# Re-timing of the pair/product pipeline, the split-off row sum, and the fold and x0 slots in the two-layer CIN tower

A Trainium2 kernel in raw Bass, reviewed for correctness before it was run.

## The reference

~~~python
import numpy as np
import jax
import jax.numpy as jnp
def _softmax(x, axis=-1):
    return jax.nn.softmax(x, axis=axis)
def _gelu(x):
    return jax.nn.gelu(x, approximate=True)
def _silu(x):
    return jax.nn.silu(x)
def _sigmoid(x):
    return jax.nn.sigmoid(x)
def _layernorm(x, axis=-1, eps=1e-05):
    m = jnp.mean(x, axis=axis, keepdims=True)
    v = jnp.var(x, axis=axis, keepdims=True)
    return (x - m) / jnp.sqrt(v + eps)
def _scatter_add(tgt, idx, src, axis=0):
    return tgt.at[idx].add(src)
def _segment_sum(src, seg, n):
    return jax.ops.segment_sum(src, seg, n)
kernel_name = 'mk_dlrm_tower_d1_rec_r8_28813f'
def setup_inputs(seed: int=0):
    np.random.seed(seed)
    _w = jnp.asarray
    def _rec_inputs():
        import jax
        import jax.numpy as jnp
        _tk = jax.random.key(seed)
        dense_ctx = jax.random.normal(jax.random.fold_in(_tk, 190), (512, 16), jnp.float32)
        ids = jnp.stack([jax.random.randint(jax.random.fold_in(_tk, 200 + f), (512,), 0, v, jnp.int32) for f, v in enumerate([125000, 1250, 12500, 12500, 12500, 12500, 1250, 1250, 125000, 1000, 1250, 1250, 1000, 125000, 125000, 125000, 1250, 1250, 125000, 125000, 1250, 12500, 1000, 12500, 12500, 1250, 1000, 1000, 1000, 1250, 1000, 1000])], axis=1)
        tbl_0 = 0.05 * jax.random.normal(jax.random.fold_in(_tk, 500 + 0), (125000, 32), jnp.float32)
        tbl_1 = 0.05 * jax.random.normal(jax.random.fold_in(_tk, 500 + 1), (1250, 32), jnp.float32)
        tbl_2 = 0.05 * jax.random.normal(jax.random.fold_in(_tk, 500 + 2), (12500, 32), jnp.float32)
        tbl_3 = 0.05 * jax.random.normal(jax.random.fold_in(_tk, 500 + 3), (12500, 32), jnp.float32)
        tbl_4 = 0.05 * jax.random.normal(jax.random.fold_in(_tk, 500 + 4), (12500, 32), jnp.float32)
        tbl_5 = 0.05 * jax.random.normal(jax.random.fold_in(_tk, 500 + 5), (12500, 32), jnp.float32)
        tbl_6 = 0.05 * jax.random.normal(jax.random.fold_in(_tk, 500 + 6), (1250, 32), jnp.float32)
        tbl_7 = 0.05 * jax.random.normal(jax.random.fold_in(_tk, 500 + 7), (1250, 32), jnp.float32)
        tbl_8 = 0.05 * jax.random.normal(jax.random.fold_in(_tk, 500 + 8), (125000, 32), jnp.float32)
        tbl_9 = 0.05 * jax.random.normal(jax.random.fold_in(_tk, 500 + 9), (1000, 32), jnp.float32)
        tbl_10 = 0.05 * jax.random.normal(jax.random.fold_in(_tk, 500 + 10), (1250, 32), jnp.float32)
        tbl_11 = 0.05 * jax.random.normal(jax.random.fold_in(_tk, 500 + 11), (1250, 32), jnp.float32)
        tbl_12 = 0.05 * jax.random.normal(jax.random.fold_in(_tk, 500 + 12), (1000, 32), jnp.float32)
        tbl_13 = 0.05 * jax.random.normal(jax.random.fold_in(_tk, 500 + 13), (125000, 32), jnp.float32)
        tbl_14 = 0.05 * jax.random.normal(jax.random.fold_in(_tk, 500 + 14), (125000, 32), jnp.float32)
        tbl_15 = 0.05 * jax.random.normal(jax.random.fold_in(_tk, 500 + 15), (125000, 32), jnp.float32)
        tbl_16 = 0.05 * jax.random.normal(jax.random.fold_in(_tk, 500 + 16), (1250, 32), jnp.float32)
        tbl_17 = 0.05 * jax.random.normal(jax.random.fold_in(_tk, 500 + 17), (1250, 32), jnp.float32)
        tbl_18 = 0.05 * jax.random.normal(jax.random.fold_in(_tk, 500 + 18), (125000, 32), jnp.float32)
        tbl_19 = 0.05 * jax.random.normal(jax.random.fold_in(_tk, 500 + 19), (125000, 32), jnp.float32)
        tbl_20 = 0.05 * jax.random.normal(jax.random.fold_in(_tk, 500 + 20), (1250, 32), jnp.float32)
        tbl_21 = 0.05 * jax.random.normal(jax.random.fold_in(_tk, 500 + 21), (12500, 32), jnp.float32)
        tbl_22 = 0.05 * jax.random.normal(jax.random.fold_in(_tk, 500 + 22), (1000, 32), jnp.float32)
        tbl_23 = 0.05 * jax.random.normal(jax.random.fold_in(_tk, 500 + 23), (12500, 32), jnp.float32)
        tbl_24 = 0.05 * jax.random.normal(jax.random.fold_in(_tk, 500 + 24), (12500, 32), jnp.float32)
        tbl_25 = 0.05 * jax.random.normal(jax.random.fold_in(_tk, 500 + 25), (1250, 32), jnp.float32)
        tbl_26 = 0.05 * jax.random.normal(jax.random.fold_in(_tk, 500 + 26), (1000, 32), jnp.float32)
        tbl_27 = 0.05 * jax.random.normal(jax.random.fold_in(_tk, 500 + 27), (1000, 32), jnp.float32)
        tbl_28 = 0.05 * jax.random.normal(jax.random.fold_in(_tk, 500 + 28), (1000, 32), jnp.float32)
        tbl_29 = 0.05 * jax.random.normal(jax.random.fold_in(_tk, 500 + 29), (1250, 32), jnp.float32)
        tbl_30 = 0.05 * jax.random.normal(jax.random.fold_in(_tk, 500 + 30), (1000, 32), jnp.float32)
        tbl_31 = 0.05 * jax.random.normal(jax.random.fold_in(_tk, 500 + 31), (1000, 32), jnp.float32)
        _rk = jax.random.fold_in(_tk, 7)
        W_top1 = 0.0606339 * jax.random.normal(jax.random.fold_in(_tk, 801), (272, 512), jnp.float32)
        W_top2 = 0.0441942 * jax.random.normal(jax.random.fold_in(_tk, 802), (512, 256), jnp.float32)
        W_top3 = 0.0625 * jax.random.normal(jax.random.fold_in(_tk, 803), (256, 1), jnp.float32)
        b_top1 = jnp.zeros((512,), jnp.float32)
        b_top2 = jnp.zeros((256,), jnp.float32)
        return (dense_ctx, ids, tbl_0, tbl_1, tbl_2, tbl_3, tbl_4, tbl_5, tbl_6, tbl_7, tbl_8, tbl_9, tbl_10, tbl_11, tbl_12, tbl_13, tbl_14, tbl_15, tbl_16, tbl_17, tbl_18, tbl_19, tbl_20, tbl_21, tbl_22, tbl_23, tbl_24, tbl_25, tbl_26, tbl_27, tbl_28, tbl_29, tbl_30, tbl_31, W_top1, b_top1, W_top2, b_top2, W_top3)
    dense_ctx, ids, tbl_0, tbl_1, tbl_2, tbl_3, tbl_4, tbl_5, tbl_6, tbl_7, tbl_8, tbl_9, tbl_10, tbl_11, tbl_12, tbl_13, tbl_14, tbl_15, tbl_16, tbl_17, tbl_18, tbl_19, tbl_20, tbl_21, tbl_22, tbl_23, tbl_24, tbl_25, tbl_26, tbl_27, tbl_28, tbl_29, tbl_30, tbl_31, W_top1, b_top1, W_top2, b_top2, W_top3 = _rec_inputs()
    def _L0_rec_setup():
        import jax, jax.numpy as jnp
        import numpy as np
        B, F, D = (512, 32, 32)
        LAYER_SIZE = [128, 128]
        def _cin_forward(inputs, filters):
            x0 = inputs
            prev = inputs
            outs = []
            for W in filters:
                z = jnp.einsum('bhd,bmd->bhmd', x0, prev)
                b, h, m, d = z.shape
                z = z.reshape(b, h * m, d)
                cur = jnp.einsum('bpd,pn->bnd', z, W[0])
                cur = jax.nn.relu(cur)
                prev = cur
                outs.append(cur)
            result = jnp.concatenate(outs, axis=1)
            return jnp.sum(result, axis=-1)
        key = jax.random.key(seed)
        k1, k2, k3 = jax.random.split(key, 3)
        inputs = jax.random.normal(k1, (B, F, D), dtype=jnp.float32)
        field_nums = [F] + LAYER_SIZE
        filter_0 = jax.random.normal(k2, (1, field_nums[0] * field_nums[0], field_nums[1]), dtype=jnp.float32) * 0.05
        filter_1 = jax.random.normal(k3, (1, field_nums[0] * field_nums[1], field_nums[2]), dtype=jnp.float32) * 0.05
        return {'inputs': inputs, 'filter_0': filter_0, 'filter_1': filter_1}
    _L0_rec_all = _L0_rec_setup()
    _L0_rec_in = {k: v for k, v in _L0_rec_all.items() if k in ('filter_0', 'filter_1')}
    del _L0_rec_all
    return {'dense_ctx': dense_ctx, 'ids': ids, 'tbl_0': tbl_0, 'tbl_1': tbl_1, 'tbl_2': tbl_2, 'tbl_3': tbl_3, 'tbl_4': tbl_4, 'tbl_5': tbl_5, 'tbl_6': tbl_6, 'tbl_7': tbl_7, 'tbl_8': tbl_8, 'tbl_9': tbl_9, 'tbl_10': tbl_10, 'tbl_11': tbl_11, 'tbl_12': tbl_12, 'tbl_13': tbl_13, 'tbl_14': tbl_14, 'tbl_15': tbl_15, 'tbl_16': tbl_16, 'tbl_17': tbl_17, 'tbl_18': tbl_18, 'tbl_19': tbl_19, 'tbl_20': tbl_20, 'tbl_21': tbl_21, 'tbl_22': tbl_22, 'tbl_23': tbl_23, 'tbl_24': tbl_24, 'tbl_25': tbl_25, 'tbl_26': tbl_26, 'tbl_27': tbl_27, 'tbl_28': tbl_28, 'tbl_29': tbl_29, 'tbl_30': tbl_30, 'tbl_31': tbl_31, 'W_top1': W_top1, 'b_top1': b_top1, 'W_top2': W_top2, 'b_top2': b_top2, 'W_top3': W_top3, 'L0_rec_filter_0': _L0_rec_in['filter_0'], 'L0_rec_filter_1': _L0_rec_in['filter_1']}
def reference(dense_ctx, ids, tbl_0, tbl_1, tbl_2, tbl_3, tbl_4, tbl_5, tbl_6, tbl_7, tbl_8, tbl_9, tbl_10, tbl_11, tbl_12, tbl_13, tbl_14, tbl_15, tbl_16, tbl_17, tbl_18, tbl_19, tbl_20, tbl_21, tbl_22, tbl_23, tbl_24, tbl_25, tbl_26, tbl_27, tbl_28, tbl_29, tbl_30, tbl_31, W_top1, b_top1, W_top2, b_top2, W_top3, L0_rec_filter_0, L0_rec_filter_1):
    import jax
    import jax.numpy as jnp
    def _L0_rec_ref(inputs, filter_0, filter_1):
        import jax, jax.numpy as jnp
        import numpy as np
        B, F, D = (512, 32, 32)
        LAYER_SIZE = [128, 128]
        def _cin_forward(inputs, filters):
            x0 = inputs
            prev = inputs
            outs = []
            for W in filters:
                z = jnp.einsum('bhd,bmd->bhmd', x0, prev)
                b, h, m, d = z.shape
                z = z.reshape(b, h * m, d)
                cur = jnp.einsum('bpd,pn->bnd', z, W[0])
                cur = jax.nn.relu(cur)
                prev = cur
                outs.append(cur)
            result = jnp.concatenate(outs, axis=1)
            return jnp.sum(result, axis=-1)
        return _cin_forward(inputs, (filter_0, filter_1))
    e = jnp.stack([tbl_0[ids[:, 0]], tbl_1[ids[:, 1]], tbl_2[ids[:, 2]], tbl_3[ids[:, 3]], tbl_4[ids[:, 4]], tbl_5[ids[:, 5]], tbl_6[ids[:, 6]], tbl_7[ids[:, 7]], tbl_8[ids[:, 8]], tbl_9[ids[:, 9]], tbl_10[ids[:, 10]], tbl_11[ids[:, 11]], tbl_12[ids[:, 12]], tbl_13[ids[:, 13]], tbl_14[ids[:, 14]], tbl_15[ids[:, 15]], tbl_16[ids[:, 16]], tbl_17[ids[:, 17]], tbl_18[ids[:, 18]], tbl_19[ids[:, 19]], tbl_20[ids[:, 20]], tbl_21[ids[:, 21]], tbl_22[ids[:, 22]], tbl_23[ids[:, 23]], tbl_24[ids[:, 24]], tbl_25[ids[:, 25]], tbl_26[ids[:, 26]], tbl_27[ids[:, 27]], tbl_28[ids[:, 28]], tbl_29[ids[:, 29]], tbl_30[ids[:, 30]], tbl_31[ids[:, 31]]], axis=1)
    z = _L0_rec_ref(e, L0_rec_filter_0, L0_rec_filter_1)
    z = z.reshape(z.shape[0], -1)
    h = jnp.concatenate([z, dense_ctx], axis=1)
    h = jnp.maximum(h @ W_top1 + b_top1, 0.0)
    h = jnp.maximum(h @ W_top2 + b_top2, 0.0)
    y = h @ W_top3
    return y
_drawn_inputs = setup_inputs
def setup_inputs(seed=0):
    import zlib
    import numpy as np
    out = dict(_drawn_inputs(seed))
    spreads = {'b_top1': (0.0, 0.446), 'b_top2': (0.0, 0.432)}
    factors = {'tbl_0': 5.965,
     'tbl_1': 5.947,
     'tbl_2': 6.225,
     'tbl_3': 6.167,
     'tbl_4': 6.127,
     'tbl_5': 5.935,
     'tbl_6': 6.407,
     'tbl_7': 6.16,
     'tbl_8': 6.054,
     'tbl_9': 6.237,
     'tbl_10': 6.054,
     'tbl_11': 6.005,
     'tbl_12': 5.876,
     'tbl_13': 5.636,
     'tbl_14': 6.067,
     'tbl_15': 6.033,
     'tbl_16': 6.167,
     'tbl_17': 5.793,
     'tbl_18': 5.944,
     'tbl_19': 6.348,
     'tbl_20': 5.824,
     'tbl_21': 5.998,
     'tbl_22': 6.138,
     'tbl_23': 5.684,
     'tbl_24': 6.014,
     'tbl_25': 6.185,
     'tbl_26': 5.808,
     'tbl_27': 6.257,
     'tbl_28': 6.252,
     'tbl_29': 6.417,
     'tbl_30': 6.376,
     'tbl_31': 6.322,
     'L0_rec_filter_1': 8.0}
    for name, (base, spread) in spreads.items():
        noise = np.random.default_rng([zlib.crc32(name.encode()), seed]).standard_normal(out[name].shape)
        drawn = base * np.exp(spread * noise) if base else spread * noise
        out[name] = jnp.asarray(drawn.astype(out[name].dtype))
    for name, factor in factors.items():
        out[name] = (out[name] * factor).astype(out[name].dtype)
    return out
~~~

## The kernel before

This version passed the check below.

~~~python
from contextlib import ExitStack
import concourse.bass as bass
from concourse import mybir
FP32 = mybir.dt.float32
FP32R = mybir.dt.float32r
INT32 = mybir.dt.int32
ALU = mybir.AluOpType
ACT = mybir.ActivationFunctionType
B, F, D = 512, 32, 32
N1 = N2 = 128
DENSE, H1, H2 = 16, 512, 256
P = 128
BLOCKS = B // P
DC = 4
COLS = DC * P
CPB = D // DC
CHUNKS = BLOCKS * CPB
HG = COLS // N2
GROUPS = F // HG
EACH = GROUPS // 2
SLOTS = DC * GROUPS
SHIFTS = F // 2
COPIES = P // F
UNROLL = 2
CPAIRS = DC // 2
TREE = 3
TOTALS = 4
DVE_PAIR = {3: 0, 7: 1, 11: 2, 15: 3, 19: 4}
DVE_LOW16, DVE_LOW = 15, 27
PE_PRODUCT = {12: 1, 17: 0, 19: 2, 22: 3, 24: 4}
PRODUCT_ORDER = [1, 0, 2, 3, 4]
ACT_X0, ACT_HIGH16, ACT_HIGH = 1, 9, 25
ACT_TURN, PE_TURN, ACT_TURNED = 4, 8, 12
STEPS = 5
def dlrm_tower(nc, ids, tables, w0_ab, w0_ba, w0_half, w1, w_top1, b_top1, w_top2, b_top2, w_top3, dense_t,
               identity, parity, x0_dram, out):
    ctx = ExitStack()
    with ctx:
        def sb(name, shape, dt=FP32):
            return ctx.enter_context(nc.sbuf_tensor(name, shape, dt))
        def sem(name):
            return ctx.enter_context(nc.semaphore(name))
        ident = sb("ident", [P, P])
        ids_sb = sb("ids_sb", [P, BLOCKS, F], INT32)
        ids_next = sb("ids_next", [P, F], INT32)
        rows_next = sb("rows_next", [P, F, D])
        rows = sb("rows", [P, BLOCKS, F, D])
        x0 = [sb(f"x0_{i}", [P, F, DC]) for i in range(2)]
        turn_in = sb("turn_in", [P, DC * F])
        turned = sb("turned", [P, P])
        x4 = [sb(f"x4_{i}", [P, COLS]) for i in range(2)]
        shifts = [sb(f"shifts_{i}", [P, STEPS, COLS]) for i in range(2)]
        pair = [sb(f"pair_{i}", [P, COLS]) for i in range(3)]
        pair16 = sb("pair16", [P, COLS])
        pair16_hl = sb("pair16_hl", [P, COLS], FP32R)
        w0_sb = sb("w0_sb", [P, STEPS - 1, N1])
        w0_t = sb("w0_t", [P, STEPS - 1, N1])
        w0_half_sb = sb("w0_half_sb", [P, N1])
        w0_half_r = sb("w0_half_r", [P, N1], FP32R)
        w0_half_hl = sb("w0_half_hl", [P, N1], FP32R)
        parity_sb = sb("parity_sb", [P, 2])
        w1_sb = sb("w1_sb", [P, F, N2])
        w1_high = sb("w1_high", [P, F * N2], FP32R)
        w1_low = sb("w1_low", [P, F * N2], FP32R)
        cur_high = [sb(f"cur_high_{i}", [P, COLS], FP32R) for i in range(2)]
        cur_low = [sb(f"cur_low_{i}", [P, COLS], FP32R) for i in range(2)]
        sum1 = sb("sum1", [P, BLOCKS, DC, P])
        acc = sb("acc", [P, 4, 2, N2])
        parts = [[sb(f"parts_{i}{j}", [P, EACH * HG * N2]) for j in range(2)] for i in range(2)]
        half = sb("half", [P, 1024 + 512])
        left = [sb(f"left_{i}", [P, 2, 2, N2]) for i in range(TOTALS)]
        total = sb("total", [P, 2, N2])
        sum2 = sb("sum2", [P, BLOCKS, 2, N2])
        z2_rows = sb("z2_rows", [P, BLOCKS, N2])
        wt1 = sb("wt1", [P, 2, H1])
        wt1_dense = sb("wt1_dense", [DENSE, H1])
        wt2 = sb("wt2", [P, H1 // P, H2])
        wt3 = sb("wt3", [P, H2 // P])
        bt1 = sb("bt1", [P, H1 // P])
        bt2 = sb("bt2", [P, H2 // P])
        dense_sb = sb("dense_sb", [DENSE, B])
        z1 = sb("z1", [P, B])
        z1_half = sb("z1_half", [P, BLOCKS, 2, P])
        z2 = sb("z2", [P, B])
        free = w1_sb[:].rearrange("p h n -> p (h n)")
        a1 = free[:, 0:H1 // P * B].rearrange("p (k b) -> p k b", b=B)
        a2 = free[:, H1 // P * B:(H1 + H2) // P * B].rearrange("p (k b) -> p k b", b=B)
        y_sb = sb("y_sb", [1, B])
        bank = [ctx.enter_context(nc.psum_tensor(f"bank{i}", [P, COLS], FP32)) for i in range(8)]
        dve_bank, act_bank, cur_bank, turn_bank = bank[0:4], bank[4:6], bank[6], bank[7]
        ids_in = sem("ids_in")
        w1_in = sem("w1_in")
        w0_in = sem("w0_in")
        top_in = sem("top_in")
        zeroed = sem("zeroed")
        w1_high_done = sem("w1_high_done")
        w1_low_done = sem("w1_low_done")
        w0_done = sem("w0_done")
        w0_half_high = sem("w0_half_high")
        gathered = sem("gathered")
        ids_moved = sem("ids_moved")
        rows_ready = sem("rows_ready")
        x0_ready = sem("x0_ready")
        turn_ready = sem("turn_ready")
        transposed = sem("transposed")
        turned_ready = sem("turned_ready")
        written = sem("written")
        loaded = sem("loaded")
        paired = sem("paired")
        high16 = sem("high16")
        low16 = sem("low16")
        multiplied = sem("multiplied")
        cur_high_ready = sem("cur_high_ready")
        cur_low_ready = sem("cur_low_ready")
        for_dve = sem("for_dve")
        for_act = sem("for_act")
        mac = sem("mac")
        act_prod = sem("act_prod")
        tree = sem("tree")
        left_free = sem("left_free")
        folded = sem("folded")
        z1_step = sem("z1_step")
        z2_turned = sem("z2_turned")
        z2_ready = sem("z2_ready")
        top_product = sem("top_product")
        top_relu = sem("top_relu")
        y_ready = sem("y_ready")
        y_out = sem("y_out")
        block = ctx.enter_context(nc.Block())
        MACS = HG * EACH
        WRITES, LOADS = 2, 1 + STEPS
        def wait(eng, semaphore, value):
            if not isinstance(value, int) or value > 0:
                eng.wait_ge(semaphore, value)
        def block_of(chunk):
            if isinstance(chunk, int):
                return chunk // CPB
            return (chunk >> (CPB.bit_length() - 1)).with_bounds(min_val=0, max_val=BLOCKS - 1)
        def in_block(chunk):
            if isinstance(chunk, int):
                return chunk % CPB
            return (chunk & (CPB - 1)).with_bounds(min_val=0, max_val=CPB - 1)
        def body_loop(eng, body):
            body(0, True, False)
            with eng.Fori(1, CHUNKS // UNROLL - 1) as turn:
                body(turn * UNROLL, False, False)
            body(CHUNKS - UNROLL, False, True)
        @block.sync
        def _(sp):
            sp.dma_start(ids_sb[:], ids.rearrange("(k p) f -> p k f", p=P)).then_inc(ids_in, 16)
            sp.dma_start(ident[:], identity).then_inc(w0_in, 16)
            sp.dma_start(w0_sb[:], w0_ab).then_inc(w0_in, 16)
            sp.dma_start(w0_t[:], w0_ba).then_inc(w0_in, 16)
            sp.dma_start(w0_half_sb[:], w0_half).then_inc(w0_in, 16)
            sp.dma_start(parity_sb[:], parity).then_inc(w0_in, 16)
            sp.dma_start(w1_sb[:], w1.rearrange("(h m) n -> m h n", h=F)).then_inc(w1_in, 16)
            sp.dma_start(wt1[:], w_top1[0:2 * P, :].rearrange("(k p) n -> p k n", p=P)).then_inc(top_in, 16)
            sp.dma_start(wt1_dense[:], w_top1[2 * P:, :]).then_inc(top_in, 16)
            sp.dma_start(wt2[:], w_top2.rearrange("(k p) n -> p k n", p=P)).then_inc(top_in, 16)
            sp.dma_start(wt3[:], w_top3).then_inc(top_in, 16)
            sp.dma_start(bt1[:], b_top1).then_inc(top_in, 16)
            sp.dma_start(bt2[:], b_top2).then_inc(top_in, 16)
            sp.dma_start(dense_sb[:], dense_t).then_inc(top_in, 16)
            def shift_through_dram(c, u):
                sp.wait_ge(turned_ready, c + 1)
                wait(sp, loaded, (c - 1) * (LOADS * 16))
                to = x0_dram[u]
                for first_field, fields in ((0, F), (F, SHIFTS)):
                    if first_field > 0:
                        wait(sp, paired, (c - 1) * STEPS)
                    sp.dma_start(to[first_field:first_field + fields, :].rearrange("f (d b) -> (f d) b", d=DC),
                                 turned[0:fields * DC, :]).then_inc(written, 16)
                sp.wait_ge(written, (c + 1) * (WRITES * 16))
                def load(dst, first_field, field_step):
                    src = bass.AP(to.tensor, to.offset + first_field * COLS,
                                  [[COLS, F], [field_step * COLS, COPIES], [1, COLS]])
                    sp.dma_start(dst, src).then_inc(loaded, 16)
                load(x4[u][:], 0, 0)
                load(shifts[u][:, 0, :], SHIFTS, 0)
                for step in range(1, STEPS):
                    load(shifts[u][:, step, :], (step - 1) * COPIES, 1)
            shift_through_dram(0, 0)
            shift_through_dram(1, 1)
            def body(first_chunk, first, last):
                for u in range(UNROLL):
                    if not last:
                        shift_through_dram(first_chunk + u + 2, u)
            body_loop(sp, body)
            sp.wait_ge(y_ready, 1)
            sp.dma_start(out.rearrange("b o -> o b"), y_sb[:]).then_inc(y_out, 16)
            sp.wait_ge(y_out, 16)
        @block.gpsimd
        def _(pool):
            pool.wait_ge(ids_in, 16)
            for f in range(F):
                nc.gpsimd.indirect_dma_start(
                    out=rows[:, 0, f, :], out_offset=None, in_=tables[f],
                    in_offset=bass.IndirectOffsetOnAxis(ids_sb[:, 0, f:f + 1], 0)).then_inc(gathered, 16)
            def sum_parts(pair_no, t):
                tile = pair_no * 2 + t % 2
                src, width, at = parts[t // 2 % 2][t % 2], EACH * HG * N2 // 2, 0
                if t % 2 == 0:
                    pool.wait_ge(act_prod, (pair_no + 1) * (2 * EACH))
                    pool.wait_ge(mac, (pair_no + 1) * (2 * MACS))
                for level in range(TREE):
                    if level > 0:
                        pool.wait_ge(tree, tile * TREE + level)
                    if level == TREE - 1:
                        dst = left[t // 2 % TOTALS][:, t % 2, :, :].rearrange("p l n -> p (l n)")
                        pool.wait_ge(left_free, pair_no + 1)
                    else:
                        dst = half[:, at:at + width]
                    nc.gpsimd.tensor_tensor(dst, src[:, 0:width], src[:, width:2 * width],
                                            ALU.add).then_inc(tree, 1)
                    src, at, width = dst, at + width, width // 2
            tiles = CPB * DC
            rows_at = tiles - 2 * DC - 3
            EARLY = F * (tiles - 1 - rows_at) // tiles
            late = {t: [] for t in range(tiles)}
            for f in range(EARLY, F):
                late[(f - EARLY) * (rows_at - 1) // (F - EARLY)].append(f)
            for f in range(EARLY):
                late[rows_at + 1 + f * (tiles - 1 - rows_at) // EARLY].append(f)
            def gather(f):
                nc.gpsimd.indirect_dma_start(
                    out=rows_next[:, f, :], out_offset=None, in_=tables[f],
                    in_offset=bass.IndirectOffsetOnAxis(ids_next[:, f:f + 1], 0)).then_inc(gathered, 16)
            def fetch_ids(k):
                nc.gpsimd.tensor_copy(ids_next[:], ids_sb[:, bass.ds(k, 1), :].rearrange(
                    "p o f -> p (o f)")).then_inc(ids_moved, 1)
                pool.wait_ge(ids_moved, k)
            def block_body(k, next_block, one_after):
                for t in range(tiles):
                    sum_parts(k * (tiles // 2) + t // 2, t)
                    if next_block and t == rows_at:
                        pool.wait_ge(gathered, (k + 2) * (F * 16))
                        nc.gpsimd.tensor_copy(
                            rows[:, bass.ds(k + 1, 1), :, :].rearrange("p o f d -> p (o f d)"),
                            rows_next[:].rearrange("p f d -> p (f d)")).then_inc(rows_ready, 1)
                        if one_after:
                            fetch_ids(k + 2)
                            pool.wait_ge(rows_ready, k + 2)
                    if (next_block and t < rows_at) or (one_after and t > rows_at):
                        for f in late[t]:
                            gather(f)
            pool.wait_ge(gathered, F * 16)
            nc.gpsimd.memset(half[:, 0:1], 0.0).then_inc(rows_ready, 1)
            fetch_ids(1)
            for f in range(EARLY):
                gather(f)
            with pool.Fori(0, BLOCKS - 2) as k:
                block_body(k, True, True)
            block_body(BLOCKS - 2, True, False)
            block_body(BLOCKS - 1, False, False)
        def rows_of(c):
            return rows[:, bass.ds(block_of(c), 1), :, bass.ds(in_block(c) * DC, DC)].rearrange("p o f d -> p (o f) d")
        def act_x0_waits(act, c):
            wait(act, act_prod, (c - 1) * (2 * EACH * CPAIRS))
            wait(act, mac, (c - 1) * (2 * MACS * CPAIRS))
        def act_x0(act, c, u):
            nc.scalar.copy(x0[u][:], rows_of(c)).then_inc(x0_ready, 1)
        def act_turn_waits(act, c):
            act.wait_ge(rows_ready, block_of(c) + 1)
            wait(act, transposed, c)
        def act_turn(act, c):
            nc.scalar.copy(turn_in[:].rearrange("p (f d) -> p f d", d=DC), rows_of(c)).then_inc(turn_ready, 1)
        def act_turned(act, c):
            act.wait_ge(transposed, c + 1)
            wait(act, written, c * (WRITES * 16))
            nc.scalar.copy(turned[:], turn_bank[:, 0:P]).then_inc(turned_ready, 1)
        def act_high16(act, c):
            act.wait_ge(paired, c * STEPS + 1)
            wait(act, multiplied, (c - 1) * STEPS + 2)
            nc.scalar.copy(pair16_hl[:], pair16[:]).then_inc(high16, 1)
        def act_high(act, c, u):
            act.wait_ge(multiplied, (c + 1) * STEPS)
            wait(act, for_dve, (c - 1) * (2 * EACH * CPAIRS))
            nc.scalar.activation(cur_high[u][:], cur_bank[:], ACT.Relu).then_inc(cur_high_ready, 1)
        @block.scalar
        def _(act):
            act.wait_ge(w0_in, 5 * 16)
            nc.scalar.copy(w0_half_r[:], w0_half_sb[:]).then_inc(w0_half_high, 1)
            act.wait_ge(w1_in, 16)
            nc.scalar.copy(w1_high[:], w1_sb[:].rearrange("m h n -> m (h n)")).then_inc(w1_high_done, 1)
            act_turn_waits(act, 0)
            act_turn(act, 0)
            act_turned(act, 0)
            act_turn_waits(act, 1)
            act_turn(act, 1)
            act_turned(act, 1)
            act_x0(act, 0, 0)
            act_high16(act, 0)
            act_high(act, 0, 0)
            def body(first_chunk, first, last):
                for u in range(UNROLL):
                    c = first_chunk + u
                    for q in range(CPAIRS):
                        pair_no = c * CPAIRS + q
                        if q == 0:
                            act.wait_ge(x0_ready, c + 1)
                        wait(act, tree, (pair_no - 2) * (2 * TREE) + TREE + 1)
                        for e in range(EACH):
                            for ab in range(2):
                                slot = q * 2 * GROUPS + 4 * e + ab
                                if slot == ACT_X0 and not (last and u == UNROLL - 1):
                                    act_x0_waits(act, c + 1)
                                if slot == ACT_TURN and not last:
                                    act_turn_waits(act, c + 2)
                                act.wait_ge(for_act, (pair_no * EACH + e) * 2 + ab + 1)
                                for i in range(HG):
                                    h, at = 2 * e * HG + i, (e * HG + i) * N2
                                    ins = nc.scalar.activation(
                                        parts[q][ab][:, at:at + N2], act_bank[ab][:, i * N2:(i + 1) * N2],
                                        ACT.Copy, scale=x0[u][:, h, 2 * q + ab:2 * q + ab + 1])
                                ins.then_inc(act_prod, 1)
                                if slot == ACT_X0 and not (last and u == UNROLL - 1):
                                    act_x0(act, c + 1, 1 - u)
                                if slot == ACT_HIGH16 and not (last and u == UNROLL - 1):
                                    act_high16(act, c + 1)
                                if slot == ACT_HIGH and not (last and u == UNROLL - 1):
                                    act_high(act, c + 1, 1 - u)
                                if slot == ACT_TURN and not last:
                                    act_turn(act, c + 2)
                                if slot == ACT_TURNED and not last:
                                    act_turned(act, c + 2)
            body_loop(act, body)
            act.wait_ge(z2_turned, 1)
            nc.scalar.copy(z2[:], bank[0][:]).then_inc(z2_ready, 1)
            act.wait_ge(top_in, 7 * 16)
            for i in range(H1 // P):
                act.wait_ge(top_product, i + 1)
                nc.scalar.activation(a1[:, i, :], bank[1 + i][:], ACT.Relu,
                                     bias=bt1[:, i:i + 1]).then_inc(top_relu, 1)
            for i in range(H2 // P):
                act.wait_ge(top_product, H1 // P + i + 1)
                nc.scalar.activation(a2[:, i, :], bank[5 + i][:], ACT.Relu,
                                     bias=bt2[:, i:i + 1]).then_inc(top_relu, 1)
            act.wait_ge(top_product, H1 // P + H2 // P + 1)
            nc.scalar.copy(y_sb[:], bank[7][0:1, :]).then_inc(y_ready, 1)
        def dve_pair(dve, c, u, step):
            dve.wait_ge(loaded, (c + 1) * (LOADS * 16))
            if step == 0:
                wait(dve, low16, c)
                wait(dve, high16, c)
                dst = pair16
            else:
                before = {1: (c - 1) * STEPS + 5, 2: (c - 1) * STEPS + 3, 3: (c - 1) * STEPS + 4,
                          4: c * STEPS + 1}[step]
                wait(dve, multiplied, before)
                dst = pair[step % 3]
            nc.vector.tensor_tensor(dst[:], shifts[u][:, step, :], x4[u][:], ALU.mult).then_inc(paired, 1)
        def dve_low16(dve, c):
            dve.wait_ge(high16, c + 1)
            nc.vector.tensor_tensor(pair16_hl[P // 2:, :], pair16[P // 2:, :], pair16_hl[P // 2:, :].bitcast(FP32),
                                    ALU.subtract).then_inc(low16, 1)
        def dve_low(dve, c, u, k):
            dve.wait_ge(cur_high_ready, c + 1)
            wait(dve, for_dve, (c - 1) * (2 * EACH * CPAIRS))
            nc.vector.scalar_tensor_tensor(
                out=cur_low[u][:], in0=cur_bank[:], scalar=0.0, in1=cur_high[u][:].bitcast(FP32),
                op0=ALU.max, op1=ALU.subtract).then_inc(cur_low_ready, 1)
            s1 = sum1[:, bass.ds(k, 1), :, :].rearrange("p o d b -> p (o d b)")
            wait(dve, cur_low_ready, c * 2)
            nc.vector.scalar_tensor_tensor(
                out=s1, in0=cur_bank[:], scalar=0.0, in1=s1, op0=ALU.max, op1=ALU.add).then_inc(cur_low_ready, 1)
        def dve_fold(dve, pair_no, q4, k):
            dve.wait_ge(tree, (pair_no + 1) * (2 * TREE))
            wait(dve, folded, pair_no)
            nc.vector.tensor_tensor(total[:], left[q4][:, :, 0, :], left[q4][:, :, 1, :],
                                    ALU.add).then_inc(left_free, 1)
            dve.wait_ge(left_free, pair_no + TOTALS + 1)
            s2 = sum2[:, bass.ds(k, 1), :, :].rearrange("p o t n -> p (o t n)")
            nc.vector.scalar_tensor_tensor(
                out=s2, in0=total[:].rearrange("p t n -> p (t n)"), scalar=0.0, in1=s2, op0=ALU.max,
                op1=ALU.add).then_inc(folded, 1)
        @block.vector
        def _(dve):
            nc.vector.memset(sum1[:], 0.0).then_inc(zeroed, 1)
            nc.vector.memset(sum2[:], 0.0).then_inc(zeroed, 1)
            nc.vector.memset(total[:], 0.0).then_inc(left_free, TOTALS)
            dve.wait_ge(w0_in, 5 * 16)
            nc.vector.tensor_tensor(w0_sb[:], w0_sb[:], w0_t[:], ALU.add).then_inc(w0_done, 1)
            dve.wait_ge(w0_half_high, 1)
            dve.wait_ge(w0_done, 1)
            nc.vector.tensor_scalar(w0_t[:, 0, :], w0_half_sb[:], parity_sb[:, 0:1], None, ALU.mult).then_inc(w0_done, 1)
            dve.wait_ge(w0_done, 2)
            nc.vector.scalar_tensor_tensor(
                out=w0_half_hl[:], in0=w0_half_r[:].bitcast(FP32), scalar=parity_sb[:, 1:2], in1=w0_t[:, 0, :],
                op0=ALU.mult, op1=ALU.add).then_inc(w0_done, 1)
            dve.wait_ge(w1_high_done, 1)
            nc.vector.tensor_tensor(w1_low[:], w1_sb[:].rearrange("m h n -> m (h n)"), w1_high[:].bitcast(FP32),
                                    ALU.subtract).then_inc(w1_low_done, 1)
            dve.wait_ge(zeroed, 2)
            for step in range(STEPS):
                dve_pair(dve, 0, 0, step)
                if step == 1:
                    dve_low16(dve, 0)
            dve_low(dve, 0, 0, 0)
            def body(first_chunk, first, last):
                for u in range(UNROLL):
                    c = first_chunk + u
                    for q in range(CPAIRS):
                        pair_no = c * CPAIRS + q
                        for e in range(EACH):
                            dve.wait_ge(for_dve, (pair_no * EACH + e + 1) * 2)
                            for n in range(e * HG, (e + 1) * HG):
                                for ab in range(2):
                                    i, h = n % HG, (2 * e + 1) * HG + n % HG
                                    before = dst = acc[:, u * CPAIRS + q, ab, :]
                                    if n == 0:
                                        before = parts[q][ab][:, 0:N2]
                                        dve.wait_ge(act_prod, pair_no * (2 * EACH) + ab + 1)
                                    else:
                                        dve.wait_ge(mac, pair_no * (2 * MACS) + 2 * n + ab - 1)
                                    if n == MACS - 1:
                                        dst = parts[q][ab][:, 0:N2]
                                    nc.vector.scalar_tensor_tensor(
                                        out=dst, in0=dve_bank[e % 2 * 2 + ab][:, i * N2:(i + 1) * N2],
                                        scalar=x0[u][:, h, 2 * q + ab:2 * q + ab + 1], in1=before, op0=ALU.mult,
                                        op1=ALU.add).then_inc(mac, 1)
                            slot = q * 2 * GROUPS + 4 * e + 3
                            if e == EACH - 2 and not (first and u == 0):
                                dve_fold(dve, pair_no - CPAIRS, (u - 1) * CPAIRS % 4 + q, block_of(c - 1))
                            if last and u == UNROLL - 1:
                                continue
                            if slot == DVE_LOW16:
                                dve_low16(dve, c + 1)
                            if slot in DVE_PAIR:
                                dve_pair(dve, c + 1, 1 - u, DVE_PAIR[slot])
                            if slot == DVE_LOW:
                                dve_low(dve, c + 1, 1 - u, block_of(c + 1))
            body_loop(dve, body)
            for q in range(CPAIRS):
                dve_fold(dve, (CHUNKS - 1) * CPAIRS + q, CPAIRS + q, BLOCKS - 1)
            dve.wait_ge(folded, CHUNKS * CPAIRS)
            nc.vector.tensor_tensor(z2_rows[:], sum2[:, :, 0, :], sum2[:, :, 1, :], ALU.add).then_inc(z1_step, 1)
            dve.wait_ge(cur_low_ready, CHUNKS * 2)
            nc.vector.tensor_tensor(z1_half[:], sum1[:, :, 0:2, :], sum1[:, :, 2:4, :], ALU.add).then_inc(z1_step, 1)
            dve.wait_ge(z1_step, 2)
            nc.vector.tensor_tensor(z1[:].rearrange("p (k b) -> p k b", k=BLOCKS), z1_half[:, :, 0, :],
                                    z1_half[:, :, 1, :], ALU.add).then_inc(z1_step, 1)
        def pe_turn(pe, c):
            pe.wait_ge(turn_ready, c + 1)
            wait(pe, turned_ready, c)
            nc.tensor.transpose(turn_bank[:, 0:P], turn_in[:], ident[:]).then_inc(transposed, 1)
        def pe_product(pe, c, step):
            if step == PRODUCT_ORDER[0]:
                wait(pe, cur_low_ready, c * 2)
            if step == 0:
                pe.wait_ge(low16, c + 1)
                ins = nc.tensor.matmul(cur_bank[:], w0_half_hl[:], pair16_hl[:], start=False, stop=False)
            else:
                pe.wait_ge(paired, c * STEPS + step + 1)
                ins = nc.tensor.matmul(cur_bank[:], w0_sb[:, step - 1, :], pair[step % 3][:],
                                       start=step == PRODUCT_ORDER[0], stop=step == PRODUCT_ORDER[-1])
            ins.then_inc(multiplied, 1)
        @block.tensor
        def _(pe):
            pe.wait_ge(w0_in, 5 * 16)
            pe_turn(pe, 0)
            pe_turn(pe, 1)
            pe.wait_ge(w0_done, 3)
            for step in PRODUCT_ORDER:
                pe_product(pe, 0, step)
            pe.wait_ge(w1_low_done, 1)
            def body(first_chunk, first, last):
                for u in range(UNROLL):
                    c = first_chunk + u
                    for q in range(CPAIRS):
                        pair_no = c * CPAIRS + q
                        for g in range(GROUPS):
                            e = g // 2
                            for ab in range(2):
                                if g % 2 == 0:
                                    dst, ready = act_bank[ab], for_act
                                    wait(pe, act_prod, (pair_no * EACH + e - 1) * 2 + ab + 1)
                                else:
                                    dst, ready = dve_bank[e % 2 * 2 + ab], for_dve
                                    wait(pe, mac, (pair_no * EACH + e - 1) * (2 * HG))
                                t = 2 * q + ab
                                cols, fields = slice(t * P, (t + 1) * P), slice(g * COLS, (g + 1) * COLS)
                                slot = q * 2 * GROUPS + 2 * g + ab
                                if slot == 0:
                                    pe.wait_ge(cur_high_ready, c + 1)
                                nc.tensor.matmul(dst[:], cur_high[u][:, cols], w1_high[:, fields],
                                                 start=True, stop=False)
                                nc.tensor.matmul(dst[:], cur_high[u][:, cols], w1_low[:, fields],
                                                 start=False, stop=False)
                                if slot == 0:
                                    pe.wait_ge(cur_low_ready, c * 2 + 1)
                                nc.tensor.matmul(dst[:], cur_low[u][:, cols], w1_high[:, fields],
                                                 start=False, stop=True).then_inc(ready, 1)
                                if slot in PE_PRODUCT and not (last and u == UNROLL - 1):
                                    pe_product(pe, c + 1, PE_PRODUCT[slot])
                                if slot == PE_TURN and not last:
                                    pe_turn(pe, c + 2)
            body_loop(pe, body)
            pe.wait_ge(z1_step, 1)
            for k in range(BLOCKS):
                last = nc.tensor.transpose(bank[0][:, k * P:(k + 1) * P], z2_rows[:, k, :], ident[:])
            last.then_inc(z2_turned, 1)
            pe.wait_ge(top_in, 7 * 16)
            pe.wait_ge(z1_step, 3)
            pe.wait_ge(act_prod, CHUNKS * DC * EACH)
            for i in range(H1 // P):
                n = slice(i * P, (i + 1) * P)
                nc.tensor.matmul(bank[1 + i][:], wt1[:, 0, n], z1[:], start=True, stop=False)
                nc.tensor.matmul(bank[1 + i][:], wt1_dense[:, n], dense_sb[:], start=False, stop=False)
                if i == 0:
                    pe.wait_ge(z2_ready, 1)
                nc.tensor.matmul(bank[1 + i][:], wt1[:, 1, n], z2[:], start=False, stop=True).then_inc(top_product, 1)
            for i in range(H2 // P):
                for k in range(H1 // P):
                    if i == 0:
                        pe.wait_ge(top_relu, k + 1)
                    ins = nc.tensor.matmul(bank[5 + i][:], wt2[:, k, i * P:(i + 1) * P], a1[:, k, :],
                                           start=k == 0, stop=k == H1 // P - 1)
                ins.then_inc(top_product, 1)
            for k in range(H2 // P):
                pe.wait_ge(top_relu, H1 // P + k + 1)
                ins = nc.tensor.matmul(bank[7][0:1, :], wt3[:, k:k + 1], a2[:, k, :], start=k == 0,
                                       stop=k == H2 // P - 1)
            ins.then_inc(top_product, 1)
def kernel(**inputs):
    import numpy as np
    import concourse.bacc as bacc
    from concourse.bass_utils import run_bass_kernel_spmd
    f0 = np.asarray(inputs["L0_rec_filter_0"]).reshape(F, F, N1)
    h, shift = np.arange(F)[:, None], np.arange(SHIFTS)[None, :]
    partner = (h + shift) % F
    def by_step(w):
        w = w.reshape(F, STEPS - 1, COPIES, N1).transpose(0, 2, 1, 3)
        return np.ascontiguousarray(w.reshape(P, STEPS - 1, N1))
    back = f0[partner, h]
    back[:, 0] = 0
    low_h = np.arange(F) % SHIFTS
    both = np.stack([f0[low_h, low_h + SHIFTS]] * 2 + [f0[low_h + SHIFTS, low_h]] * 2, axis=1)
    odd = np.arange(P) % 2
    arrays = {
        "ids_dram": np.ascontiguousarray(inputs["ids"]),
        "w0_ab_dram": by_step(f0[h, partner]),
        "w0_ba_dram": by_step(back),
        "w0_half_dram": np.ascontiguousarray(both.reshape(P, N1)),
        "parity_dram": np.stack([odd, 1 - 2 * odd], axis=1).astype(np.float32),
        "w1_dram": np.asarray(inputs["L0_rec_filter_1"]).reshape(F * N1, N2),
        "w_top1_dram": np.asarray(inputs["W_top1"]),
        "b_top1_dram": np.ascontiguousarray(np.asarray(inputs["b_top1"]).reshape(H1 // P, P).T),
        "w_top2_dram": np.asarray(inputs["W_top2"]),
        "b_top2_dram": np.ascontiguousarray(np.asarray(inputs["b_top2"]).reshape(H2 // P, P).T),
        "w_top3_dram": np.ascontiguousarray(np.asarray(inputs["W_top3"]).reshape(H2 // P, P).T),
        "dense_dram": np.ascontiguousarray(np.asarray(inputs["dense_ctx"]).T),
        "identity_dram": np.eye(P, dtype=np.float32),
    }
    for f in range(F):
        arrays[f"table_{f}_dram"] = np.asarray(inputs[f"tbl_{f}"])
    nc = bacc.Bacc("TRN2", target_bir_lowering=False, num_devices=1)
    ap = {n: nc.dram_tensor(n, a.shape, mybir.dt.from_np(a.dtype), kind="ExternalInput").ap()
          for n, a in arrays.items()}
    out = nc.dram_tensor("y_dram", (B, 1), FP32, kind="ExternalOutput").ap()
    x0_dram = nc.dram_tensor("x0_scratch", (2, F + SHIFTS, COLS), FP32, kind="Internal").ap()
    dlrm_tower(nc, ap["ids_dram"], [ap[f"table_{f}_dram"] for f in range(F)], ap["w0_ab_dram"], ap["w0_ba_dram"],
               ap["w0_half_dram"], ap["w1_dram"], ap["w_top1_dram"], ap["b_top1_dram"], ap["w_top2_dram"],
               ap["b_top2_dram"], ap["w_top3_dram"], ap["dense_dram"], ap["identity_dram"], ap["parity_dram"],
               x0_dram, out)
    r = run_bass_kernel_spmd(nc, [arrays], core_ids=[0])
    return r.results[0]["y_dram"]
~~~

## The change

The edit re-spaces the work that prepares chunk c+1 among the matmul slots of chunk c. The pair products are now built in the order 1, 0, 2, 3, 4 and multiplied in the order 1, 2, 3, 0, 4, so the half-shift product with its high/low split gets more slack. The layer-1 row sum leaves `dve_low` and becomes `dve_sum`, with its own semaphore `summed`. The tensor engine still starts the next chunk once `cur_low` is ready. Wait counts are derived from the order lists through `products_before` and `PAIR_ORDER.index`.

~~~diff
--- before.py
+++ after.py
@@ -24,14 +24,16 @@
 UNROLL = 2
 CPAIRS = DC // 2
 TREE = 3
 TOTALS = 4
-DVE_PAIR = {3: 0, 7: 1, 11: 2, 15: 3, 19: 4}
-DVE_LOW16, DVE_LOW = 15, 27
-PE_PRODUCT = {12: 1, 17: 0, 19: 2, 22: 3, 24: 4}
-PRODUCT_ORDER = [1, 0, 2, 3, 4]
-ACT_X0, ACT_HIGH16, ACT_HIGH = 1, 9, 25
-ACT_TURN, PE_TURN, ACT_TURNED = 4, 8, 12
+DVE_PAIR = {3: 1, 7: 0, 11: 2, 15: 3, 19: 4}
+PAIR_ORDER = list(DVE_PAIR.values())
+PE_PRODUCT = {9: 1, 14: 2, 18: 3, 20: 0, 23: 4}
+PRODUCT_ORDER = list(PE_PRODUCT.values())
+ACT_HIGH16, DVE_LOW16 = 12, 15
+ACT_HIGH, DVE_LOW, DVE_SUM = 25, 27, 3
+ACT_X0 = 17
+ACT_TURN, PE_TURN, ACT_TURNED = 4, 8, 13
 STEPS = 5
 def dlrm_tower(nc, ids, tables, w0_ab, w0_ba, w0_half, w1, w_top1, b_top1, w_top2, b_top2, w_top3, dense_t,
                identity, parity, x0_dram, out):
     ctx = ExitStack()
@@ -111,8 +113,9 @@
         low16 = sem("low16")
         multiplied = sem("multiplied")
         cur_high_ready = sem("cur_high_ready")
         cur_low_ready = sem("cur_low_ready")
+        summed = sem("summed")
         for_dve = sem("for_dve")
         for_act = sem("for_act")
         mac = sem("mac")
         act_prod = sem("act_prod")
@@ -139,8 +142,10 @@
         def in_block(chunk):
             if isinstance(chunk, int):
                 return chunk % CPB
             return (chunk & (CPB - 1)).with_bounds(min_val=0, max_val=CPB - 1)
+        def products_before(chunk, step):
+            return (chunk - 1) * STEPS + PRODUCT_ORDER.index(step) + 1
         def body_loop(eng, body):
             body(0, True, False)
             with eng.Fori(1, CHUNKS // UNROLL - 1) as turn:
                 body(turn * UNROLL, False, False)
@@ -268,10 +273,10 @@
             act.wait_ge(transposed, c + 1)
             wait(act, written, c * (WRITES * 16))
             nc.scalar.copy(turned[:], turn_bank[:, 0:P]).then_inc(turned_ready, 1)
         def act_high16(act, c):
-            act.wait_ge(paired, c * STEPS + 1)
-            wait(act, multiplied, (c - 1) * STEPS + 2)
+            act.wait_ge(paired, c * STEPS + PAIR_ORDER.index(0) + 1)
+            wait(act, multiplied, products_before(c, 0))
             nc.scalar.copy(pair16_hl[:], pair16[:]).then_inc(high16, 1)
         def act_high(act, c, u):
             act.wait_ge(multiplied, (c + 1) * STEPS)
             wait(act, for_dve, (c - 1) * (2 * EACH * CPAIRS))
@@ -343,27 +348,27 @@
                 wait(dve, low16, c)
                 wait(dve, high16, c)
                 dst = pair16
             else:
-                before = {1: (c - 1) * STEPS + 5, 2: (c - 1) * STEPS + 3, 3: (c - 1) * STEPS + 4,
-                          4: c * STEPS + 1}[step]
+                before = products_before(c + 1, 1) if step == 4 else products_before(c, {1: 4}.get(step, step))
                 wait(dve, multiplied, before)
                 dst = pair[step % 3]
             nc.vector.tensor_tensor(dst[:], shifts[u][:, step, :], x4[u][:], ALU.mult).then_inc(paired, 1)
         def dve_low16(dve, c):
             dve.wait_ge(high16, c + 1)
             nc.vector.tensor_tensor(pair16_hl[P // 2:, :], pair16[P // 2:, :], pair16_hl[P // 2:, :].bitcast(FP32),
                                     ALU.subtract).then_inc(low16, 1)
-        def dve_low(dve, c, u, k):
+        def dve_low(dve, c, u):
             dve.wait_ge(cur_high_ready, c + 1)
             wait(dve, for_dve, (c - 1) * (2 * EACH * CPAIRS))
             nc.vector.scalar_tensor_tensor(
                 out=cur_low[u][:], in0=cur_bank[:], scalar=0.0, in1=cur_high[u][:].bitcast(FP32),
                 op0=ALU.max, op1=ALU.subtract).then_inc(cur_low_ready, 1)
-            s1 = sum1[:, bass.ds(k, 1), :, :].rearrange("p o d b -> p (o d b)")
-            wait(dve, cur_low_ready, c * 2)
+        def dve_sum(dve, c):
+            s1 = sum1[:, bass.ds(block_of(c), 1), :, :].rearrange("p o d b -> p (o d b)")
+            wait(dve, summed, c)
             nc.vector.scalar_tensor_tensor(
-                out=s1, in0=cur_bank[:], scalar=0.0, in1=s1, op0=ALU.max, op1=ALU.add).then_inc(cur_low_ready, 1)
+                out=s1, in0=cur_bank[:], scalar=0.0, in1=s1, op0=ALU.max, op1=ALU.add).then_inc(summed, 1)
         def dve_fold(dve, pair_no, q4, k):
             dve.wait_ge(tree, (pair_no + 1) * (2 * TREE))
             wait(dve, folded, pair_no)
             nc.vector.tensor_tensor(total[:], left[q4][:, :, 0, :], left[q4][:, :, 1, :],
@@ -390,13 +395,13 @@
             dve.wait_ge(w1_high_done, 1)
             nc.vector.tensor_tensor(w1_low[:], w1_sb[:].rearrange("m h n -> m (h n)"), w1_high[:].bitcast(FP32),
                                     ALU.subtract).then_inc(w1_low_done, 1)
             dve.wait_ge(zeroed, 2)
-            for step in range(STEPS):
+            for step in PAIR_ORDER:
                 dve_pair(dve, 0, 0, step)
-                if step == 1:
+                if step == PAIR_ORDER[3]:
                     dve_low16(dve, 0)
-            dve_low(dve, 0, 0, 0)
+            dve_low(dve, 0, 0)
             def body(first_chunk, first, last):
                 for u in range(UNROLL):
                     c = first_chunk + u
                     for q in range(CPAIRS):
@@ -418,24 +423,26 @@
                                         out=dst, in0=dve_bank[e % 2 * 2 + ab][:, i * N2:(i + 1) * N2],
                                         scalar=x0[u][:, h, 2 * q + ab:2 * q + ab + 1], in1=before, op0=ALU.mult,
                                         op1=ALU.add).then_inc(mac, 1)
                             slot = q * 2 * GROUPS + 4 * e + 3
-                            if e == EACH - 2 and not (first and u == 0):
+                            if slot == DVE_SUM:
+                                dve_sum(dve, c)
+                            if e == (3, 1)[q] and not (first and u == 0):
                                 dve_fold(dve, pair_no - CPAIRS, (u - 1) * CPAIRS % 4 + q, block_of(c - 1))
                             if last and u == UNROLL - 1:
                                 continue
                             if slot == DVE_LOW16:
                                 dve_low16(dve, c + 1)
                             if slot in DVE_PAIR:
                                 dve_pair(dve, c + 1, 1 - u, DVE_PAIR[slot])
                             if slot == DVE_LOW:
-                                dve_low(dve, c + 1, 1 - u, block_of(c + 1))
+                                dve_low(dve, c + 1, 1 - u)
             body_loop(dve, body)
             for q in range(CPAIRS):
                 dve_fold(dve, (CHUNKS - 1) * CPAIRS + q, CPAIRS + q, BLOCKS - 1)
             dve.wait_ge(folded, CHUNKS * CPAIRS)
             nc.vector.tensor_tensor(z2_rows[:], sum2[:, :, 0, :], sum2[:, :, 1, :], ALU.add).then_inc(z1_step, 1)
-            dve.wait_ge(cur_low_ready, CHUNKS * 2)
+            dve.wait_ge(summed, CHUNKS)
             nc.vector.tensor_tensor(z1_half[:], sum1[:, :, 0:2, :], sum1[:, :, 2:4, :], ALU.add).then_inc(z1_step, 1)
             dve.wait_ge(z1_step, 2)
             nc.vector.tensor_tensor(z1[:].rearrange("p (k b) -> p k b", k=BLOCKS), z1_half[:, :, 0, :],
                                     z1_half[:, :, 1, :], ALU.add).then_inc(z1_step, 1)
@@ -444,14 +451,14 @@
             wait(pe, turned_ready, c)
             nc.tensor.transpose(turn_bank[:, 0:P], turn_in[:], ident[:]).then_inc(transposed, 1)
         def pe_product(pe, c, step):
             if step == PRODUCT_ORDER[0]:
-                wait(pe, cur_low_ready, c * 2)
+                wait(pe, summed, c)
             if step == 0:
                 pe.wait_ge(low16, c + 1)
                 ins = nc.tensor.matmul(cur_bank[:], w0_half_hl[:], pair16_hl[:], start=False, stop=False)
             else:
-                pe.wait_ge(paired, c * STEPS + step + 1)
+                pe.wait_ge(paired, c * STEPS + PAIR_ORDER.index(step) + 1)
                 ins = nc.tensor.matmul(cur_bank[:], w0_sb[:, step - 1, :], pair[step % 3][:],
                                        start=step == PRODUCT_ORDER[0], stop=step == PRODUCT_ORDER[-1])
             ins.then_inc(multiplied, 1)
         @block.tensor
@@ -486,9 +493,9 @@
                                                  start=True, stop=False)
                                 nc.tensor.matmul(dst[:], cur_high[u][:, cols], w1_low[:, fields],
                                                  start=False, stop=False)
                                 if slot == 0:
-                                    pe.wait_ge(cur_low_ready, c * 2 + 1)
+                                    pe.wait_ge(cur_low_ready, c + 1)
                                 nc.tensor.matmul(dst[:], cur_low[u][:, cols], w1_high[:, fields],
                                                  start=False, stop=True).then_inc(ready, 1)
                                 if slot in PE_PRODUCT and not (last and u == UNROLL - 1):
                                     pe_product(pe, c + 1, PE_PRODUCT[slot])
~~~

## The check

The check is the build for the chip, then a run in the instruction-level simulator with its race detector on. The run must end, and the outputs must be finite and agree with the reference within bounds. The ways it can end:

A. it passes
B. a data race: two accesses to the same memory (SBUF, PSUM or DRAM) that nothing orders, a PSUM bank conflict among them
C. a semaphore race: a wait that different increments can meet, or an increment or clear that is not ordered with a wait and can change what the wait sees
D. deadlock or hang: instructions wait on each other for ever, whether the build finds the cycle, the simulator stops, or the run times out
E. NaN or inf turns up in an output or on the way
F. wrong values: finite, but they differ from the reference by more than the check allows
G. a read of memory that was never written or still holds another tile's data, or an access out of bounds
H. the build refuses the kernel: no space, an operand or instruction that the hardware rules do not allow, or a check of the builder such as low-precision accumulation
I. the chip stops the program with an error

## The review, before the run

Constants: 32 chunks, 5 steps, 32 PE slots per chunk. ACT slots are 16q+4e+ab and DVE slots are 16q+4e+3. Every new key exists on its engine: PE 8, 9, 14, 18, 20, 23; ACT 4, 12, 13, 17, 25; DVE 3, 7, 11, 15, 19, 27. Nothing is silently skipped.

**`cur_bank` (bank 6), the least trusted place.** It is read by `act_high(c)`, `dve_low(c)` and now, a chunk later, by `dve_sum(c)` at DVE slot 3.
- `dve_sum` has no wait on the products. The earlier `dve_low(c)` on the same engine already waited `cur_high_ready >= c+1`, which implies `multiplied >= (c+1)*5`.
- The next overwrite is product 1 of c+1 at PE slot 9. It waits `summed >= c+1`, which `dve_sum(c)` supplies.
- At slot 0 the PE also waited `cur_high_ready` and `cur_low_ready` for c+1. All three readers are therefore ordered, and no PE write shares the bank with a read.

**Counts.** `cur_low_ready` now rises once per chunk, and its remaining wait is `c + 1`. The former `c*2` waits in `pe_product` and at the end became `summed` waits. `dve_sum` stands before the `continue`, so it runs for chunks 0 to 31 and `dve.wait_ge(summed, CHUNKS)` is met. Read-after-write on `sum1` is covered by `wait(dve, summed, c)` and the memset by `zeroed`. `block_of(c)` names the same block the old call passed.

**`pair[step % 3]`.** Steps 1 and 4 share `pair[1]`.
- Step 4 waits `products_before(c+1, 1)` = 5c+1, the same chunk's product 1.
- Step 1 waits `products_before(c, 4)` = 5c, the previous chunk's last product.
- Steps 2 and 3 wait 5(c-1)+2 and 5(c-1)+3, which match their places in [1, 2, 3, 0, 4].
- PE waits on `paired` are +1, +3, +4 and +5 for steps 1, 2, 3 and 4, matching [1, 0, 2, 3, 4].

**`pair16` and `pair16_hl`.** `act_high16` waits `paired >= 5c+2` (step 0 is second) and `multiplied >= 5(c-1)+4` (product 0 is fourth). Product 0 waits `low16`, which follows `high16`. The rewrite of `pair16` waits both.

**Accumulation group.** Product 1 has start and product 4 has stop. Step 0 has neither and is now fourth, so it never opens the bank. Only the fp32 summation order changes.

**Prologue.** DVE runs 1, 0, 2, 3, low16, 4, and the PE runs 1, 2, 3, 0, 4. Pair 4 needs `multiplied >= 1`, which comes first. Waits for chunk 0 are zero or negative and are dropped by `wait`.

**Deadlock.** PE 9 needs DVE 3. PE 14 needs DVE 11. PE 18 and 20 need DVE 15, which needs ACT 12, which needs DVE 7 and PE 12. DVE 19 needs PE 9. PE 23 needs DVE 19. ACT 25 needs PE 23. DVE 27 needs ACT 25. Every edge goes backwards in slots, so there is no cycle.

**Loads.** `act_turned(c+2)` at ACT 13 follows `act_high16(c+1)` at ACT 12, whose `paired` wait implies `loaded >= (c+2)*96`. Chunk c+2's loads therefore still cannot start before chunk c+1's have landed. The Trainium skill's DMA page warns about two transfers in flight on one semaphore; in the loop that case stays closed between the loads of different chunks. The start-up of chunks 0 and 1 is unchanged.

**`x0`.** The write at ACT 17 waits `act_prod >= 16c` and `mac >= 64c`, so chunk c-1's readers of that buffer are done. DVE's reads follow the new chunk's `act_prod`, which follows `x0_ready`.

**Folds.** They move to DVE 15 and 23 but stay in pair order, so `folded` and `left_free` still count the same. Pool's pair 2c needs `left_free >= 2c+1`, met by a fold one chunk earlier. The `left` indices are unchanged.

**Tail.** Bank 6 is reused in the top MLP after `z1_step >= 3`, which follows the `summed` wait. Shapes and dtypes are unchanged, and one extra semaphore is well inside the 256.

A 94%, B 2%, C 1%, D 1%, E 0%, F 1%, G 0%, H 1%, I 0%.

Forecast: A.

## The result

The version passed the check.

## Which parts matter

Each of these was run through the same check:

- the change without its part at lines 448 to 490 (from `wait(pe, cur_low_ready, c * 2)`) of the kernel before: deadlocked ("DeadlockException: Deadlock detected! / simulate(): machine quiescent with 9 timeline(s) still parked — deadlock: /   core 0 I-1575: parked on SemWait { wait: SyncWait { sync_type: semaphore, id: 126, ant_name: Some("for_act"), wait_mode: sem_ge_imm, wait_value: Some(7), wait_reg: None }, receive_overhead_ns: 8 }")

## Why

The riskiest move is the split of `dve_low`. `cur_low_ready` used to rise twice per chunk and now rises once, because the row sum moved to `dve_sum`, which raises `summed`. Every wait on the old count had to move too.

The run without the part at lines 448 to 490 shows what happens when the tensor engine's waits stay behind. That part holds three wait edits, all reverted together, and the arithmetic picks the one that bites first.
- In chunk 0 after its matmul at slot 9, the PE issues product 1 of chunk 1. With the old line it waits `wait(pe, cur_low_ready, c * 2)`, which is 2. Only `dve_low` of chunk 0 has run, so the count is 1.
- The next increment is `dve_low` of chunk 1, later in code order, at DVE slot 27 of chunk 0. It waits `cur_high_ready >= 2`, so it waits for `act_high` of chunk 1.
- `act_high` needs `multiplied >= 10`, all five products of chunk 1, and the first of them is the one the PE has not issued.

The tool message agrees. PE slots 0, 1, 4, 5, 8 and 9 raise `for_act` to 6, and the seventh increment belongs to PE slot 12. ACT at slot 12 waits for 7, which is the printed `wait_value: Some(7)`. The message prints one of nine parked timelines, so the parked PE is derived by counting.

The other two reverted waits do not explain that stop. The old `paired` count for step 1 asks for one pair too many, at DVE slot 7, which the PE can reach. The old `cur_low_ready` wait of `c * 2 + 1` first becomes too large at slot 0 of chunk 1, which is never reached.

In the passing version `wait(pe, summed, c)` orders the new start of `cur_bank` after its last reader. `dve_sum` of chunk c stands at DVE slot 3 and the overwrite at PE slot 9. Pair 1 is also issued after `dve_sum` on the DVE, and product 1 waits for it. Whether that queue order alone would satisfy the race detector was not run.

`dve_sum` stands before the `continue`, so `summed` reaches 32. Placed after it, chunk 31 would be skipped and `dve.wait_ge(summed, CHUNKS)` would never be met (not run).

The order lists carry two counts that matter.
- Pair 0 is now second, so `act_high16` waits `PAIR_ORDER.index(0) + 1`, that is 2 past the chunk's base. The old count of 1 would be met by pair 1, and ACT could copy `pair16` before it is written (not run).
- Pair 4 reuses `pair[1]` and waits for product 1 of its own chunk. In the prologue this is the only ordering, since no `for_dve` wait stands between the pairs there. A count taken from the previous chunk would drop it (not run).

Several other new counts are backed up by earlier waits. Before DVE or ACT touches chunk c+1's pairs, `dve_low` or `act_high` of chunk c has already required all five products of chunk c.

The accumulation group stays sound. Product 1 is first and carries `start`, product 4 is last and carries `stop`, and step 0, now fourth, carries neither.

The moved `x0` slot and folds were in both runs, so no run isolates them. By the code, `act_x0_waits` still requires `act_prod >= 16c` and `mac >= 64c`, and the folds keep pair order.

## On a chip

Whether the re-spacing makes the kernel faster on a chip rests on nothing shown.

## The review in hindsight

The forecast was right. The step that decided it was counting `cur_low_ready` as one increment per chunk and then finding every wait on it: slot 0 became `c + 1`, the product wait, the row sum's own wait and the final wait became `summed`. That is where the run with the part left out deadlocks, so the review checked the place that carries the change. Its slot-by-slot list of dependencies also covers the edge that closed the cycle in that run, since PE 9 needing DVE 3 is allowed while PE 9 needing DVE 27 is not.

One thin spot is that the review does not say which `products_before` waits other waits already imply. Most are already implied by `act_high` or `dve_low` of the previous chunk. The one for step 4 in the prologue is the only ordering there, and the review, which names the shared `pair[1]` and gives the right count for it, does not say that nothing else orders that reuse in the prologue.

## What to carry to other kernels

When an instruction that raised a semaphore is moved to a semaphore of its own, recount every wait on the old one, on every engine. Past the first chunk, a wait left at the old multiple asks for an increment from a later chunk or for one that never comes, and if the increment depends on the waiter, the machine stops, as the run with the old tensor-engine waits did. When reading such a stop, turn the printed wait value back into a slot number, because the printed waiter may be only downstream of the engine that is stuck.
